# A change to a kernel

A Trainium2 kernel in raw Bass. Each change is traced through the code before it is run; then its result is given, and at the end why.

## The inputs

From the reference program:

~~~python
kernel_name = 'mk_decoder_postln_d2_seqx_r8_4c7071'
~~~

The reference program's inputs, by name, type and shape:

~~~text
x: float32 [8, 256, 128]
ctx_1024: float32 [8, 512, 128]
mask_BxS2_ff1: float32 [8, 512]
L0_attn_w_qkv: float32 [384, 128]
L0_attn_w_proj: float32 [128, 128]
L0_attn_b_proj: float32 [128]
L0_attn_rel_bias: float32 [257, 16]
L0_xattn_cos: float32 [512, 32]
L0_xattn_sin: float32 [512, 32]
L0_xattn_ln_lat_g: float32 [128]
L0_xattn_ln_lat_b: float32 [128]
L0_xattn_ln_ctx_g: float32 [128]
L0_xattn_ln_ctx_b: float32 [128]
L0_xattn_Wq: float32 [128, 1024]
L0_xattn_Wkv: float32 [128, 2048]
L0_xattn_Wo: float32 [1024, 128]
L0_xattn_bo: float32 [128]
L0_ffn_weight: float32 [128, 128]
L0_ffn_ln_gamma: float32 [128]
L0_ffn_ln_beta: float32 [128]
L1_attn_Wi: float32 [128, 128]
L1_attn_bi: float32 [128]
L1_attn_Ws: float32 [128, 128]
L1_attn_bs: float32 [128]
L1_attn_Wo: float32 [128, 128]
L1_attn_bo: float32 [128]
L1_attn_A: float32 [128, 128]
L1_attn_B: float32 [128, 128]
L1_attn_C: float32 [128, 128]
L1_xattn_wq: float32 [128, 128]
L1_xattn_wk: float32 [128, 128]
L1_xattn_wv: float32 [128, 128]
L1_xattn_ln_gamma: float32 [128]
L1_xattn_ln_beta: float32 [128]
L1_xattn_dense_w: float32 [128, 128]
L1_xattn_dense_b: float32 [128]
L1_ffn_weight: float32 [128, 128]
L1_ffn_bias: float32 [128]
~~~

## The kernel

This version passes the check below. Parts that the changes do not touch are left out, as marked.

~~~python
from collections import namedtuple
from contextlib import ExitStack
import numpy as np
import concourse.bass as bass
from concourse import mybir
F32 = mybir.dt.float32
F32R = mybir.dt.float32r
BF16 = mybir.dt.bfloat16
U32 = mybir.dt.uint32
ALU = mybir.AluOpType
ACT = mybir.ActivationFunctionType
AX_X = mybir.AxisListType.X
B, T, D = 8, 256, 128
S = 512
P = 128
QT = T // P
KB = S // P
NT = B * QT
H = 16
# ... lines 20 to 23 left out
DH = 64
HALF = DH // 2
# ... lines 26 to 37 left out
EPS_LN = 1e-5
# ... lines 39 to 45 left out
S_EXP = (range(10, 14), range(14, 19), range(19, 24), range(24, 29))
# ... lines 47 to 79 left out
def number_jobs():
    jobs, queries_done, keys_done, done, bank, last_of_bank = {}, [], [], {"act": 0, "dve": 0}, None, {}
    def add(key, kind, target, second):
# ... lines 83 to 102 left out
SELF_NORMS = 3
UNITS = 2 * PAIRS
HALVES = 2 * PAIRS
Z_FIRST = 512
# ... lines 107 to 109 left out
WINDOWS = T // WINDOW_STEPS
# ... lines 111 to 116 left out
        self.eng, self.sem, self.k = eng, sem, 0
    def link(self, instruction):
        self.k += 1
        instruction.then_inc(self.sem, 1)
        self.eng.wait_ge(self.sem, self.k)
def rows(ap, parts, offset, dims):
    return bass.AP(tensor=ap.tensor, offset=ap.offset + offset, ap=[list(parts)] + [list(d) for d in dims])
def decoder(nc, a, out):
    with ExitStack() as ctx:
        def sb(name, shape, dt=F32):
            return ctx.enter_context(nc.sbuf_tensor(name, shape, dt))
        def sem(name):
            return ctx.enter_context(nc.semaphore(name))
# ... lines 130 to 139 left out
        minus_half = sb("minus_half", [P, 8])
        minus_one = sb("minus_one", [P, 4])
        epsilons = sb("epsilons", [P, 3, 8])
# ... lines 143 to 180 left out
        row_rec = sb("row_rec", [P, QT, H, HD])
        rec_t = sb("rec_t", [P, T])
        xbp = sb("xbp", [P, QT, D])
        x1 = sb("x1", [P, QT, D])
        pt = sb("pt", [P, 2, 512])
        o0 = sb("o0", [P, T])
        ctx_t = sb("ctx_t", [P, S])
        cn = sb("cn", [P, KB, D])
        cn_raw = ctx_t
# ... lines 190 to 199 stand in the diff
        keep_pair = sb("keep_pair", [P, B, KB, 2])
        y = sb("y", [P, QT, D])
        lat = sb("lat", [P, QT, D])
        lat_raw = x_t
        lat_s = sb("lat_s", [P, 2, 2, T], F32R)
        k_cos = sb("k_cos", [P, S])
        k_sin = sb("k_sin", [P, S])
        kr = sb("kr", [P, 2, S])
        qh = sb("qh", [P, 2, T])
# ... lines 209 to 212 left out
        on = sb("on", [P, PAIRS, T])
        x2 = sb("x2", [P, NT, D])
# ... lines 215 to 220 left out
        x5 = prob1[:, 8:16, :].rearrange("p k (t d) -> p (k t) d", d=D)
# ... lines 222 to 227 left out
        f_all = v[:, :, :, :].rearrange("p g k c -> p (g k c)").rearrange("p (t d) -> p t d", d=D)
        x4 = f_all
        x4_rows = bias_mask[:, :, :].rearrange("p h c -> p (h c)")[:, 0:WINDOWS * D].rearrange("p (t d) -> p t d", d=D)
# ... lines 231 to 235 left out
        small = sb("small", [P, 16])
        den = sb("den", [P, H])
        (F_MAX, F_SUM, F_ALL, BETA, INV_BETA, F_INV, F_SCALE, Q_DOWN, Q_MAX, Q_SCALE, Q_INV) = (
# ... lines 239 to 241 left out
        peak = sb("peak", [P, 5])
        tail_bias = sb("tail_bias", [P, 8])
        scaled = prob0[:, :, :]
        scaled_down = prob[:, 1, :, :].rearrange("p k (t d) -> p (k t) d", d=D)
        level = f_all
# ... lines 247 to 286 left out
        dense_rstd = sem("dense_rstd")
        dense_normed = sem("dense_normed")
        dense_ready = sem("dense_ready")
        x5_ready = sem("x5_ready")
        x5_var = sem("x5_var")
        x5_rstd = sem("x5_rstd")
        x5_last = sem("x5_last")
        w_top_ready = sem("w_top_ready")
        w_top_full = sem("w_top_full")
        q_scale_ready = sem("q_scale_ready")
        scaled_ready = sem("scaled_ready")
        red_ready = sem("red_ready")
        ident16_ready = sem("ident16_ready")
        q8_ready = sem("q8_ready")
        x5b_ready = sem("x5b_ready")
        out_ready = sem("out_ready")
        consts_made = sem("consts_made")
        mask_ready = sem("mask_ready")
        first_in = sem("first_in")
        weights_in = sem("weights_in")
        ctx_cols_in = sem("ctx_cols_in")
        scratch_out = sem("scratch_out")
        bias_in = sem("bias_in")
        x_in = sem("x_in")
        ctx_in = sem("ctx_in")
        a_full = sem("a_full")
        a_free = sem("a_free")
        d_full = sem("d_full")
        d_free = sem("d_free")
        var_ready = sem("var_ready")
        rstd_ready = sem("rstd_ready")
# ... lines 318 to 357 left out
        out_done = sem("out_done")
# ... lines 359 to 372 left out
        def _(sp):
            loads = {first_in: 0, weights_in: 0, ctx_cols_in: 0}
            def load(dst, src, slow=False, signal=weights_in):
                loads[signal] += 1
                sp.dma_start(dst, src, allow_slow_non_contiguous=slow).then_inc(signal, 16)
# ... lines 378 to 389 left out
            sp.dma_start(xb[:, :, :], a["x"][0].rearrange("(k p) d -> p k d", p=P)).then_inc(x_in, 16)
            sp.dma_start(cb[:, :, :], a["ctx_1024"][0].rearrange("(k p) d -> p k d", p=P)).then_inc(ctx_in, 16)
# ... lines 392 to 396 left out
            sp.wait_ge(d_free, 2)
            sp.dma_start(scratch, rel_row).then_inc(scratch_out, 16)
            row("L1_xattn_ln_gamma", l1_g)
            row("L1_xattn_ln_beta", l1_b)
            sp.wait_ge(scratch_out, 16)
            sp.dma_start(bias_mask[:, :, :], rows(scratch, (1, P), 0, [(SCRATCH, H), (1, BAND)])).then_inc(bias_in, 16)
# ... lines 403 to 418 left out
            def load_next(b, src):
                sp.wait_ge(a_free, n(b, ACT_JOBS, SETUP_A + A_X + 1))
                sp.wait_ge(xbp_ready, n(b, 1, 1))
                sp.dma_start(xb[:, :, :], a["x"][src].rearrange("(k p) d -> p k d", p=P)).then_inc(x_in, 16)
                sp.wait_ge(a_free, n(b, ACT_JOBS, SETUP_A + A_CTX + 1))
                sp.wait_ge(cn_ready, n(b, 1, 1))
                sp.dma_start(cb[:, :, :], a["ctx_1024"][src].rearrange("(k p) d -> p k d", p=P)).then_inc(ctx_in, 16)
            for b in range(1, B):
                load_next(b - 1, b)
            sp.wait_ge(y_full, B - 1)
            for k, name in ((M_WI, "L1_attn_Wi"), (M_WS, "L1_attn_Ws"), (M_WO, "L1_attn_Wo"), (M_A, "L1_attn_A"),
                            (M_B, "L1_attn_B"), (M_C, "L1_attn_C"), (M_FFN0, "L0_ffn_weight"),
                            (M_FFN1, "L1_ffn_weight")):
                sp.dma_start(mats[:, k, :], a[name]).then_inc(mats_in, 16)
            x4_of_batch = x4_dram.rearrange("k (i b) d -> b k i d", b=B)
            for k in range(1, WINDOWS + 2):
                if k - 1 < WINDOWS:
                    sp.wait_ge(x4_ready, k)
                    sp.dma_start(x4_dram[k - 1], x4[:, k - 1, :]).then_inc(x4_out, 16)
                if k >= 2:
                    w = k - 2
                    sp.wait_ge(att_ready, w + 1)
                    sp.dma_start(att_dram[w], att[:, w, :]).then_inc(att_out, 16)
                    sp.wait_ge(att_out, 16 * (w + 1))
                    sp.wait_ge(mixed_in, 16 * w)
                    sp.dma_start(mixed[:, w, :].rearrange("p (i e) -> p i e", e=HD),
                                 rows(att_dram, (HD, P), w * P * D, [(B * D, WINDOW_STEPS), (1, HD)]),
                                 allow_slow_non_contiguous=True).then_inc(mixed_in, 16)
                if k - 1 < WINDOWS:
# ... lines 448 to 457 stand in the diff
            link = chain.link
            g = nc.gpsimd
            g.memset(ones[:, :], 1.0)
            g.memset(minus_half[:, :], -0.5)
            g.memset(minus_one[:, :], -1.0)
            for k, eps in enumerate(EPSILONS):
                g.memset(epsilons[:, k, :], eps)
            g.memset(ident[:, :], 0.0)
            g.memset(head_mask[:, :], 1.0)
# ... lines 467 to 477 left out
            g.tensor_tensor(mask_of_8[:, :], head_mask[:, 0:H // 2], head_mask[:, H // 2:H],
                            ALU.add).then_inc(mask_ready, 1)
            pool.wait_ge(mask_ready, 1)
            def rstd_of(before, k, count, eps, half=0, ready=var_ready, done=rstd_ready):
                tiles = slice(4 * half, 4 * half + count)
                pool.wait_ge(ready, before + k + 1)
                link(g.tensor_tensor(var_eps[:, tiles], mv[:, tiles, 1],
                                     epsilons[:, EPSILONS.index(eps), tiles], ALU.add))
                g.tensor_tensor(rstd[:, tiles], var_eps[:, tiles], minus_half[:, tiles],
                                ALU.pow).then_inc(done, 1)
            def scale_and_bias(before):
                scale, bias = act_scale[:, 0, :], act_bias[:, :]
                pool.wait_ge(var_ready, before + 1)
                link(g.tensor_tensor(var_eps[:, 4:8], mv[:, 4:8, 1], epsilons[:, 0, 4:8], ALU.add))
                link(g.tensor_tensor(scale, var_eps[:, 4:8], minus_half[:, 4:8], ALU.pow))
                link(g.tensor_tensor(bias, mv[:, 4:8, 0], scale, ALU.mult))
                g.tensor_tensor(bias, bias, minus_one[:, :], ALU.mult).then_inc(rstd_ready, 1)
            def self_attention(b, slot, norms, after=True):
                if slot == S_X:
# ... lines 497 to 499 left out
                    g.tensor_tensor(xbp[:, :, :], xb[:, :, :], b_proj[:, :].unsqueeze(1).broadcast_to([P, QT, D]),
                                    ALU.add).then_inc(xbp_ready, 1)
                if slot == S_CTX:
                    scale_and_bias(norms)
                if slot in S_KV_SCALE:
                    half = S_KV_SCALE.index(slot)
                    scale = act_scale[:, 1 + half, :]
                    if half == 0:
                        if b == 0:
                            pool.wait_ge(weights_in, 16 * SETUP_LOADS)
                            g.tensor_tensor(kv_factor[:, :, :, 1], keep[:, :, :], keep[:, :, :], ALU.mult)
                            g.tensor_copy(keep_pair[:, :, :, 0], keep[:, :, :])
                            link(g.tensor_tensor(keep_pair[:, :, :, 1], keep[:, :, :], keep[:, :, :], ALU.mult))
# ... lines 513 to 516 left out
                    link(g.tensor_tensor(var_eps[:, 4:8], mv[:, 4:8, 1], epsilons[:, EPSILONS.index(1e-6), 4:8], ALU.add))
                    link(g.tensor_tensor(scale, var_eps[:, 4:8], minus_half[:, 4:8], ALU.pow))
                    g.tensor_tensor(scale, scale,
                                    kv_factor[:, b, 2 * half:2 * half + 2, :].rearrange("p k t -> p (k t)"),
                                    ALU.mult).then_inc(kv_scale_ready, 1)
                if slot in S_AFFINE:
# ... lines 523 to 525 left out
                    row, op = (l1_g, ALU.mult) if first else (l1_b, ALU.add)
# ... lines 527 to 531 left out
                if slot == S_PROJ:
                    rstd_of(norms, 1, QT, EPS_LN)
                if slot == S_X1:
                    rstd_of(norms, 2, QT, EPS_LN)
                    pool.wait_ge(x1_ready, n(b, 1, 1))
                    x2_b = x2[:, bass.ds(b * QT, QT), :]
                    g.tensor_tensor(x2_b, x1[:, :, :], b_wo[:, :].unsqueeze(1).broadcast_to([P, QT, D]),
                                    ALU.add).then_inc(x1p_ready, 1)
            def rotate(key):
                pool.wait_ge(p_free["dve"], KEYS_DONE[key])
                g.tensor_tensor(kr[:, key % 2, :], k_cos[:, :], k_sin[:, :], ALU.add).then_inc(kr_ready, 1)
# ... lines 543 to 547 left out
            def batch(b, last=False):
                for p in range(PAIRS):
                    pair = n(b, PAIRS, p)
                    def slots(lo, hi):
                        for i in range(lo, hi if not last else lo):
# ... lines 553 to 558 left out
                    link(g.tensor_tensor(psum[:, p % 2, :], pp[:, 0, :], pp[:, 1, :], ALU.add))
                    pool.wait_ge(clamped, 2 * pair + 2)
                    link(g.tensor_tensor(psum[:, p % 2, :], psum[:, p % 2, :], pp[:, 2, :], ALU.add))
                    slots(2, 4)
                    g.tensor_tensor(psum[:, p % 2, :], psum[:, p % 2, :], pp[:, 3, :],
                                    ALU.add).then_inc(psum_ready, 1)
# ... lines 565 to 567 left out
                    if p == 0 and b >= 1:
                        rstd_of(b - 1, 0, QT, EPS_LN, ready=y_var_ready, done=y_rstd_ready)
# ... lines 570 to 573 left out
            rstd_of(B - 1, 0, QT, EPS_LN, ready=y_var_ready, done=y_rstd_ready)
# ... lines 575 to 578 left out
            for k in range(4):
                rstd_of(norms, k, 4, 1e-3, half=k % 2)
            for k in range(4):
                rstd_of(norms + 4, k, 4, EPS_LN, half=k % 2)
            def rstd_of_window(at, eps, var, done, count):
                pool.wait_ge(var, count)
                link(g.tensor_tensor(var_eps[:, at:at + 1], mv[:, at, 1:2], epsilons[:, EPSILONS.index(eps), 0:1],
                                     ALU.add))
                g.tensor_tensor(rstd[:, at:at + 1], var_eps[:, at:at + 1], minus_half[:, 0:1],
                                ALU.pow).then_inc(done, 1)
            def scale_dense(k):
                rstd_of_window(W_DENSE, 1e-6, dense_var, dense_rstd, k + 1)
            def finish_dense(k):
                pool.wait_ge(dense_normed, k + 1)
                link(g.tensor_tensor(mixed[:, k, :], mixed[:, k, :], l1_g[:, :], ALU.mult))
                g.tensor_tensor(mixed[:, k, :], mixed[:, k, :], l1_b[:, :], ALU.add).then_inc(dense_ready, 1)
            for k in range(1, WINDOWS + 1):
                rstd_of_window(W_X4, EPS_LN, x4_var, x4_rstd, k)
# ... lines 597 to 599 left out
                if k >= 4:
                    finish_dense(k - 4)
            def add_bias(k):
                part = slice(4 * k, 4 * k + 4)
                pool.wait_ge(x5_ready, k + 1)
                if k == 3:
                    pool.wait_ge(x5_last, 1)
                g.tensor_tensor(x2[:, part, :], x5[:, part, :], b_ffn[:, :].unsqueeze(1).broadcast_to([P, 4, D]),
                                ALU.add).then_inc(x5b_ready, 1)
            late = norms + 8
            def affine_of(k, count=4):
                at = slice(4 * (k % 2), 4 * (k % 2) + count)
                pool.wait_ge(var_ready, late + k + 1)
                if 2 <= k < 6:
                    pool.wait_ge(x5_ready, k - 1)
                if k >= 6:
                    pool.wait_ge(out_ready, k - 5)
                link(g.tensor_tensor(var_eps[:, at], mv[:, at, 1], epsilons[:, 0, at], ALU.add))
                link(g.tensor_tensor(rstd[:, at], var_eps[:, at], minus_half[:, at], ALU.pow))
                link(g.tensor_tensor(tail_bias[:, at], mv[:, at, 0], rstd[:, at], ALU.mult))
                g.tensor_tensor(tail_bias[:, at], tail_bias[:, at], minus_one[:, 0:count], ALU.mult).then_inc(rstd_ready, 1)
            affine_of(0)
            scale_dense(13)
# ... lines 623 to 639 stand in the diff
            act.wait_ge(mask_ready, 1)
            act.wait_ge(a_full, 1)
            s.activation(sin_t[:, :], bank_a[:, :], ACT.Identity, scale=sign[:, 0:1]).then_inc(a_free, 1)
            def evacuate(b, job, dst, src, free=True, **kw):
                act.wait_ge(a_full, n(b, ACT_JOBS, SETUP_A + job + 1))
                i = s.activation(dst, src, ACT.Identity, **kw)
                if free:
                    i.then_inc(a_free, 1)
            def apply_norm(norms):
                act.wait_ge(rstd_ready, norms + 1)
                for i in range(KB):
                    last = s.activation(cn[:, i, :], cb[:, i, :], ACT.Identity, scale=act_scale[:, 0, i:i + 1],
                                        bias=act_bias[:, i:i + 1])
                return last
            def self_attention(b, slot, norms):
                if slot == S_CTX_NORM:
                    apply_norm(norms).then_inc(cn_ready, 1)
                if slot in S_KV_OUT:
# ... lines 658 to 661 left out
                    for i in range(4):
                        dst = (k1[:, 2 * half + i // 2, :], v1[:, 2 * half + i // 2, 0:D])[i % 2]
                        last = s.activation(dst, bank_d[:, i * D:(i + 1) * D], ACT.Identity,
                                            scale=act_scale[:, 1 + half, i:i + 1])
# ... lines 666 to 673 left out
                if slot in S_MASKED:
# ... lines 675 to 677 left out
                    for jj in HEAD_PAIRS[at:at + 2]:
                        s.activation(km[:, jj, :], k0[:, :], ACT.Identity,
                                     scale=mask_of_8[:, jj:jj + 1]).then_inc(km_ready, 1)
                for j in range(G):
                    if slot in S_EXP[j]:
                        i, count = S_EXP[j].index(slot), len(S_EXP[j])
# ... lines 684 to 686 left out
                        for qt, g in heads[i * 8 // count:(i + 1) * 8 // count]:
# ... lines 688 to 691 left out
                        if i == count - 1:
# ... lines 693 to 698 left out
                if slot == S_LAT:
                    by_feature = dict(scale=cols[:, LAT_G:LAT_G + 1], bias=cols[:, LAT_B:LAT_B + 1])
                    evacuate(b, A_LAT, lat_raw[:, :], bank_a[:, 0:T], free=False, **by_feature)
                    s.activation(lat_s[:, b % 2, 0, :], bank_a[:, 0:T], ACT.Identity, **by_feature).then_inc(a_free, 1)
                if slot == S_CN:
                    if b == 0:
                        act.wait_ge(ctx_cols_in, 16 * 2)
                    by_feature = dict(scale=cols[:, CTX_G:CTX_G + 1], bias=cols[:, CTX_B:CTX_B + 1])
                    evacuate(b, A_CN, cn_raw[:, :], bank_a[:, :], free=False, **by_feature)
                    s.activation(cn_s[:, b % 2, 0, :], bank_a[:, :], ACT.Identity, **by_feature).then_inc(a_free, 1)
            def values(job, half):
                act.wait_ge(p_full, job.full)
                s.activation(v[:, job.target % 2, 2 * half:2 * half + 2, :],
                             prep_bank[job.bank].rearrange("p (k c) -> p k c", k=2),
                             ACT.Identity).then_inc(p_free["act"], 1)
            def queries(job):
                act.wait_ge(p_full, job.full)
                s.activation(qh[:, job.target % 2, :], prep_bank[job.bank][:, 0:T],
                             ACT.Identity).then_inc(p_free["act"], 1)
            def split_weights():
# ... lines 719 to 725 left out
                s.activation(wv_s[:, 0, :], wkv_nat[:, INNER:2 * INNER], ACT.Identity).then_inc(weights_high, 1)
# ... lines 727 to 733 left out
            def batch(b, last=False):
                for p in range(PAIRS):
                    pair = n(b, PAIRS, p)
                    def exps(u):
# ... lines 738 to 740 left out
                        s.activation(prob[:, p % 2, 2 * u:2 * u + 2, :].rearrange("p k (h q) -> p h k q", h=2),
                                     sc[:, 0:2, :].rearrange("p h (k q) -> p h k q", k=2), ACT.Exp,
                                     scale=DH ** -0.5).then_inc(exp_done, 1)
                    def slots(lo, hi):
                        for i in range(lo, hi if not last else lo):
# ... lines 746 to 769 left out
            def late(job, dst, src, **kw):
                act.wait_ge(ta_full, job)
                s.activation(dst, src, ACT.Identity, **kw).then_inc(ta_free, 1)
            late(1, tail[:, 0:3, :].rearrange("p k d -> p (k d)"), bank_a[:, 0:3 * D])
            for k in range(4):
                late(2 + k, f_t[:, 512 * k:512 * k + 512], bank_a[:, :], scale=cols[:, FFN_G:FFN_G + 1],
                     bias=cols[:, FFN_B:FFN_B + 1])
            for k in range(4):
                late(6 + k, x3_t.rearrange("p (t b) -> p b t", b=B)[:, 2 * k:2 * k + 2, :],
# ... lines 779 to 784 left out
            def copies(k, i):
                if i == 6 and 0 <= k - 2 < WINDOWS:
                    act.wait_ge(att_t_full, k - 1)
                    s.activation(att_t, ob[:, 0:P], ACT.Identity).then_inc(att_t_ready, 1)
                if i == 8 and 0 <= k - 1 < WINDOWS:
                    act.wait_ge(x4_t_full, k)
                    s.activation(x4_t, bank_a[:, 0:P], ACT.Identity).then_inc(x4_t_ready, 1)
                if i == 12 and 0 <= k - 3 < WINDOWS:
                    act.wait_ge(mixed_t_full, k - 2)
                    s.activation(mixed_t, bank_a[:, 0:P], ACT.Identity).then_inc(mixed_t_ready, 1)
# ... lines 795 to 798 left out
            def apply_affine(k, dst, src, count, ready):
                act.wait_ge(rstd_ready, late_norms + k + 1)
                for i in range(count):
                    at = 4 * (k % 2) + i
                    last = s.activation(dst[:, i, :], src[:, i, :], ACT.Identity, scale=rstd[:, at:at + 1],
                                        bias=tail_bias[:, at:at + 1])
                last.then_inc(ready, 1)
            def normalize_x5(k, count=4):
                part = slice(4 * k, 4 * k + count)
                apply_affine(k, x5[:, part, :], x4_rows[:, part, :], count, x5_ready)
            def scale_x5(k):
                part = slice(4 * k, 4 * k + 4)
# ... lines 811 to 817 stand in the diff
                act.wait_ge(ta_full, 10 + k)
                s.activation(q8_t[:, :], bank_a[:, 0:256].bitcast(BF16), ACT.Identity).then_inc(ta_free, 1)
            def normalize_last(k):
                part = slice(4 * k, 4 * k + 4)
                apply_affine(4 + k, f_all[:, part, :], x2[:, part, :], 4, out_ready)
            for i in (6, 8, 12):
                copies(WINDOWS, i)
            copies(WINDOWS + 1, 6)
            normalize_x5(0)
            copies(WINDOWS + 1, 12)
# ... lines 828 to 846 stand in the diff
            link = chain.link
            w = nc.vector
            for block_row in range(4):
                lo = HALF * block_row
                w.memset(sign[lo:lo + HALF, :], 1.0 if block_row % 2 == 1 else -1.0)
            dve.wait_ge(first_in, 16 * FIRST_LOADS)
            for t in range(2):
                w.tensor_copy(trig_rep[:, t], trig_nat[:, t].unsqueeze(2).broadcast_to([P, KB, 4, HALF]))
            w.memset(rel_row, MASKED).then_inc(trig_ready, 1)
# ... lines 856 to 863 left out
            for half in range(2):
                w.bn_stats(stats[:, half, :], w_l1kv[:, half * D:(half + 1) * D])
            link(w.memset(stats[:, 2, 0:1], 0.0))
            for half in range(2):
                w.bn_aggr(mv[:, half, :], stats[:, half, :])
            link(w.memset(stats[:, 2, 0:1], 0.0))
            for half in range(2):
                tile = w_l1kv[:, half * D:(half + 1) * D]
                last = w.tensor_scalar(tile, tile, mv[:, half, 0:1], None, ALU.subtract)
            last.then_inc(kv_centred, 1)
            def band_of(h, count):
                band = bias_mask[:, h, 0:count]
                return bass.AP(tensor=band.tensor, offset=band.offset + count - 1, ap=[list(band.ap[0]), [-1, count]])
            def measure(tiles, half=0, ready=var_ready):
                for i, tile in enumerate(tiles):
                    last = w.bn_stats(stats[:, 4 * half + i, :], tile)
                link(last)
                for i in range(len(tiles)):
                    last = w.bn_aggr(mv[:, 4 * half + i, :], stats[:, 4 * half + i, :])
                last.then_inc(ready, 1)
            def statistics(before, k, tiles):
                measure(tiles)
                dve.wait_ge(rstd_ready, before + k + 1)
            def normalize(dsts, tiles, half=0):
                for i, (dst, tile) in enumerate(zip(dsts, tiles)):
                    at = 4 * half + i
                    last = w.tensor_scalar(dst, tile, mv[:, at, 0:1], rstd[:, at:at + 1], ALU.subtract, ALU.mult)
                return last
            def in_turns(count, first_part, second_part):
                for k in range(count + 1):
                    if k < count:
# ... lines 895 to 899 left out
            def tiles_of(t, count):
                return [t[:, i, :] for i in range(count)]
            def self_attention(b, slot, norms):
                if slot == S_CTX:
# ... lines 904 to 906 left out
                    measure(tiles_of(cb, KB), 1)
                if slot == S_Q:
                    bank_ready(b, D_Q)
                    w.tensor_scalar(q0[:, :], bank_d[:, 0:T], HD ** -0.5, None, ALU.mult).then_inc(d_free, 1)
                if slot == S_V:
                    bank_ready(b, D_V)
                    for t in range(QT):
                        last = w.tensor_tensor(vm[:, t],
                                               bank_d2[:, t * D:(t + 1) * D].unsqueeze(1).broadcast_to([P, G, D]),
                                               quad_mask[:, :, :], ALU.mult)
                    last.then_inc(d_free, 1)
                if slot in S_SCORE:
                    at = S_SCORE.index(slot)
                    bank_ready(b, D_SCORE + at)
                    for h, bank in ((HEAD_PAIRS[at], bank_d), (HEAD_PAIRS[at] + H // 2, bank_d2)):
                        g, j = divmod(h, G)
                        w.tensor_tensor_reduce(prob0[:, h, :], bank[:, 0:P], band_of(h, P), 1.0, 0.0, ALU.add, ALU.max,
                                               row_max[:, 0, j, g:g + 1])
                        last = w.tensor_tensor_reduce(prob1[:, h, WINDOW:T], bank[:, P:P + BAND], band_of(h, BAND),
                                                      1.0, 0.0, ALU.add, ALU.max, row_max[:, 1, j, g:g + 1])
                    last.then_inc(d_free, 1)
                    if at % 2 == 1:
                        dve.wait_ge(d_free, n(b, DVE_JOBS, SETUP_D + D_SCORE + at + 1))
                        w.tensor_scalar(neg_max[:, :, j, :], row_max[:, :, j, :], -1.0, None,
                                        ALU.mult).then_inc(neg_ready, 1)
# ... lines 932 to 937 left out
                if slot == S_RELU:
                    dve.wait_ge(kv_ready, n(b, 1, 1))
                    w.tensor_scalar(k1[:, :, :], k1[:, :, :], 0.0, 1e-6, ALU.max, ALU.add).then_inc(k1_ready, 1)
# ... lines 941 to 946 left out
                if slot == S_DIVIDE:
                    dve.wait_ge(o0_full, n(b, 1, 1))
                    dve.wait_ge(a_free, n(b, ACT_JOBS, SETUP_A + A_REC + 1))
                    w.tensor_tensor(o0[:, :], o0_bank[:, 0:T], rec_t[:, :], ALU.mult).then_inc(o0_ready, 1)
                if slot == S_PROJ:
                    bank_ready(b, D_PROJ)
                    dve.wait_ge(xbp_ready, n(b, 1, 1))
                    w.tensor_tensor(y[:, :, :],
                                    bank_d[:, 0:QT * D].rearrange("p (q d) -> p q d", q=QT), xbp[:, :, :],
                                    ALU.add).then_inc(d_free, 1)
                    dve.wait_ge(d_free, n(b, DVE_JOBS, SETUP_D + D_PROJ + 1))
                    measure(tiles_of(y, QT))
                if slot == S_X1:
                    dve.wait_ge(rstd_ready, norms + 2)
                    normalize(tiles_of(x1, QT), tiles_of(y, QT)).then_inc(x1_ready, 1)
                    dve.wait_ge(x1_ready, n(b, 1, 1))
                    measure(tiles_of(x1, QT))
                if slot == S_LATN:
                    dve.wait_ge(rstd_ready, norms + 3)
                    normalize(tiles_of(lat, QT), tiles_of(x1, QT)).then_inc(lat_ready, 1)
                if slot == S_KV_SUM:
# ... lines 968 to 970 left out
                    w.scalar_tensor_tensor(out=kv_sums[:, b, 0:D], in0=l1_b[:, :], scalar=kv_sums[:, b, D + 1:D + 2],
                                           in1=kv_sums[:, b, 0:D], op0=ALU.mult, op1=ALU.add).then_inc(d_free, 1)
                if slot == S_LAT:
                    dve.wait_ge(a_free, n(b, ACT_JOBS, SETUP_A + A_LAT + 1))
                    w.tensor_tensor(lat_s[:, b % 2, 1, :], lat_raw[:, :], lat_s[:, b % 2, 0, :].bitcast(F32),
                                    ALU.subtract).then_inc(lat_split, 1)
                if slot == S_CN:
                    dve.wait_ge(a_free, n(b, ACT_JOBS, SETUP_A + A_CN + 1))
                    w.tensor_tensor(cn_s[:, b % 2, 1, :], cn_raw[:, :], cn_s[:, b % 2, 0, :].bitcast(F32),
                                    ALU.subtract).then_inc(cn_split, 1)
            def keys(job, key, part):
                dve.wait_ge(p_full, job.full)
                bank = prep_bank[job.bank][:, :]
                if part == "a":
                    if key >= 1:
                        dve.wait_ge(kr_ready, key)
                    w.tensor_tensor(k_cos[:, :], bank, cos_t[:, :], ALU.mult).then_inc(p_free["dve"], 1)
                else:
                    w.tensor_tensor(k_sin[:, :], bank, sin_t[:, :], ALU.mult).then_inc(p_free["dve"], 1)
            def split_weights():
# ... lines 991 to 998 left out
                w.tensor_tensor(wv_s[:, 1, :], wkv_nat[:, INNER:2 * INNER], wv_s[:, 0, :].bitcast(F32),
                                ALU.subtract).then_inc(weights_split, 1)
# ... lines 1001 to 1010 left out
            def attended(pair):
# ... lines 1012 to 1019 left out
                w.tensor_tensor(on[:, p, :], bank[:, 0:T], o_rec[:, :], ALU.mult).then_inc(on_ready, 1)
            def add_output(b):
                dve.wait_ge(x1p_ready, b + 1)
                dve.wait_ge(y_full, b + 1)
                w.tensor_tensor(y[:, :, :], ob[:, 0:QT * D].rearrange("p (q d) -> p q d", q=QT),
                                x2[:, b * QT:(b + 1) * QT, :], ALU.add).then_inc(y_free, 1)
                dve.wait_ge(y_free, b + 1)
                measure(tiles_of(y, QT), 0, y_var_ready)
            def normalize_output(b):
# ... lines 1029 to 1031 left out
                w.tensor_copy(x2[:, b * QT:(b + 1) * QT, :], x1[:, :, :]).then_inc(x2_ready, 1)
# ... lines 1033 to 1075 left out
            def normalize_f(k):
                dve.wait_ge(rstd_ready, base_norms + k + 1)
                normalize(f_tiles(f_all, k), f_tiles(x2, k), k % 2).then_inc(f_ready, 1)
# ... lines 1079 to 1081 left out
            w.tensor_reduce(cell(F_SUM), mats[:, M_FFN0, :], AX_X, ALU.add,
                            apply_absolute_value=True).then_inc(red_ready, 1)
            dve.wait_ge(td_full, 1)
            w.tensor_scalar(cell(BETA), bank_d[:, 0:1], 1.0 / (D * D), None, ALU.mult).then_inc(td_free, 1)
# ... lines 1086 to 1099 left out
            for k in range(4):
                dve.wait_ge(ta_free, 2 + k)
                last = w.tensor_reduce(cell(F_MAX + k), f_t[:, 512 * k:512 * k + 512], AX_X, ALU.max,
                                       apply_absolute_value=True)
            link(last)
            w.tensor_reduce(cell(Q_MAX), cell(F_MAX, 4), AX_X, ALU.max).then_inc(red_ready, 1)
            dve.wait_ge(td_full, 4)
            w.tensor_reduce(diag2[0:1, 0:1], bank_d[0:1, 0:P], AX_X, ALU.max).then_inc(td_free, 1)
# ... lines 1108 to 1112 left out
            for k in range(4):
                part = f_t[:, 512 * k:512 * k + 512]
                link(w.tensor_scalar(part, part, QB, cell(F_INV), ALU.mult, ALU.mult))
                limit = float(np.float32(QB - 1e-5))
                w.tensor_scalar(part, part, -limit, limit, ALU.max, ALU.min).then_inc(f_quantized, 1)
            pre3 = (t4, k_cos[:, :].rearrange("p (t d) -> p t d", d=D))
            def add_product(k):
                dve.wait_ge(td_full, 6 + k)
                w.scalar_tensor_tensor(out=pre3[k % 2], in0=bank_d[:, :].rearrange("p (t d) -> p t d", d=D),
                                       scalar=cell(F_SCALE), in1=x2[:, 4 * k:4 * k + 4, :], op0=ALU.mult,
                                       op1=ALU.add).then_inc(td_free, 1)
                dve.wait_ge(td_free, 6 + k)
                measure(tiles_of(pre3[k % 2], 4), k % 2)
            def normalize_x3(k):
                if k >= 1:
                    dve.wait_ge(ta_full, 5 + k)
                dve.wait_ge(rstd_ready, base_norms + 4 + k + 1)
                normalize(tiles_of(t4b, 4), tiles_of(pre3[k % 2], 4), k % 2).then_inc(x3_ready, 1)
# ... lines 1131 to 1133 left out
            w.tensor_tensor(kvm.rearrange("p b (h d) -> p b h d", d=HD),
                            kv_sums[:, 0:B, 0:D].rearrange("p b (h d) -> p b h d", d=HD), hm,
                            ALU.mult).then_inc(kvm_ready, 1)
            def measure_window(at, tile, ready):
                link(w.bn_stats(stats[:, at, :], tile))
                w.bn_aggr(mv[:, at, :], stats[:, at, :]).then_inc(ready, 1)
            def normalize_window(at, dst, tile):
                return w.tensor_scalar(dst, tile, mv[:, at, 0:1], rstd[:, at:at + 1], ALU.subtract, ALU.mult)
            def rectify_queries(k):
# ... lines 1143 to 1145 left out
                link(w.tensor_scalar(q1_t, bank_a[:, 0:P], cols[:, L1_G:L1_G + 1], cols[:, L1_B:L1_B + 1], ALU.mult,
                                     ALU.add))
                link(w.tensor_scalar(q1_t, q1_t, 0.0, 1e-6, ALU.max, ALU.add))
                key_sums = kv_sums[:, :, D].unsqueeze(1).broadcast_to([P, WINDOW_STEPS, B])
                w.tensor_tensor(k_weighed.rearrange("p (i b) -> p i b", b=B), q1_t.rearrange("p (i b) -> p i b", b=B),
                                key_sums, ALU.mult).then_inc(q1_ready, 1)
            def divide_attended(k):
                dve.wait_ge(att_full, k + 1)
                link(w.tensor_scalar(den[:, :], ob[:, P:P + H], 1e-6, None, ALU.add))
                link(w.reciprocal(den[:, :], den[:, :]))
                w.tensor_tensor(att[:, k, :].rearrange("p (h e) -> p h e", e=HD),
                                ob[:, 0:P].rearrange("p (h e) -> p h e", e=HD),
                                den[:, :].unsqueeze(2).broadcast_to([P, H, HD]), ALU.mult).then_inc(att_ready, 1)
# ... lines 1159 to 1161 left out
            def normalize_dense(k):
                dve.wait_ge(dense_rstd, k + 1)
                normalize_window(W_DENSE, mixed[:, k, :], bank_d2[:, 0:D]).then_inc(dense_normed, 1)
            def round8(dst, src, lev, scale):
                link(w.tensor_scalar(src, src, scale, None, ALU.mult))
                link(w.tensor_scalar(lev.bitcast(U32), src.bitcast(U32), 0x7F800000, None, ALU.bitwise_and))
                link(w.tensor_scalar(lev, lev, FP8_MIN_NORMAL, FP8_ROUND, ALU.max, ALU.mult))
                link(w.tensor_tensor(src, src, lev, ALU.add))
                return w.tensor_tensor(dst, src, lev, ALU.subtract)
            w.tensor_reduce(w_top[:, :], mats[:, M_FFN1, :], AX_X, ALU.max,
                            apply_absolute_value=True).then_inc(w_top_ready, 1)
            dve.wait_ge(w_top_full, 1)
            w.tensor_reduce(diag2[0:1, 1:2], ob[0:1, 0:P], AX_X, ALU.max).then_inc(w_top_ready, 1)
            dve.wait_ge(w_top_full, 2)
            link(w.tensor_scalar(cell(Q_SCALE + 1), ob[:, P:P + 1], 1e-12, None, ALU.max))
            link(w.reciprocal(cell(Q_SCALE + 1), cell(Q_SCALE + 1)))
            link(w.tensor_scalar(cell(Q_SCALE + 1), cell(Q_SCALE + 1), FP8_MAX, None, ALU.mult))
            round8(w8[:, 0, :], mats[:, M_FFN1, :], w_round, cell(Q_SCALE + 1)).then_inc(w_top_ready, 1)
            for k in range(1, WINDOWS + 1):
# ... lines 1181 to 1192 left out
                if k >= 4:
                    normalize_dense(k - 4)
# ... lines 1195 to 1199 left out
            late = B * SELF_NORMS + 8
            def add_rows(k, count=4):
                part = slice(4 * k, 4 * k + count)
                if k == 0:
                    dve.wait_ge(x4_rows_in, 16 * WINDOWS)
                if k >= 2:
                    dve.wait_ge(rstd_ready, late + k - 1)
                dve.wait_ge(dense_ready, 4 * k + count)
                link(w.tensor_tensor(x4_rows[:, part, :], x4_rows[:, part, :], mixed[:, part, :], ALU.add))
                measure(tiles_of(x4_rows[:, part, :], count), k % 2)
            def find_peak(k, count=4):
                dve.wait_ge(x5_ready, k + 1)
                return w.tensor_reduce(peak[:, k:k + 1], x5[:, 4 * k:4 * k + count, :], mybir.AxisListType.XY, ALU.max,
                                       apply_absolute_value=True)
            end = WINDOWS - 1
            rectify_queries(end)
            add_rows(0)
            divide_attended(end)
            measure_dense(13)
            add_rows(1)
# ... lines 1220 to 1242 stand in the diff
            w.tensor_reduce(diag2[0:1, 2:3], bank_d[0:1, 0:P], AX_X, ALU.max).then_inc(td_free, 1)
            dve.wait_ge(td_full, job + 1)
            link(w.tensor_scalar(cell(Q_SCALE), bank_d[:, 0:1], 1e-12, None, ALU.max))
            link(w.reciprocal(cell(Q_SCALE), cell(Q_SCALE)))
            w.tensor_scalar(cell(Q_DOWN), cell(Q_SCALE), FP8_MAX / SHIFT, None, ALU.mult)
            w.tensor_scalar(cell(Q_SCALE), cell(Q_SCALE), FP8_MAX, None, ALU.mult).then_inc(q_scale_ready, 1)
            dve.wait_ge(q_scale_ready, 1)
            link(w.tensor_tensor(cell(Q_INV), cell(Q_SCALE), cell(Q_SCALE + 1), ALU.mult))
            link(w.reciprocal(cell(Q_INV), cell(Q_INV)))
            w.tensor_scalar(cell(Q_INV), cell(Q_INV), -SHIFT, None, ALU.mult).then_inc(td_free, 1)
# ... lines 1253 to 1262 stand in the diff
            def add_last(k):
                part = slice(4 * k, 4 * k + 4)
                res = x2[:, part, :]
                if k == 0:
                    dve.wait_ge(td_free, job + 1)
                dve.wait_ge(x5b_ready, k + 1)
                dve.wait_ge(td_full, job + 2 + k)
# ... lines 1270 to 1277 stand in the diff
            quantize(2)
            add_last(1)
# ... lines 1280 to 1285 stand in the diff
            def turn(out_ap, in_ap):
                return nc.tensor.transpose(out_ap, in_ap, ident[0:in_ap.shape[0], 0:in_ap.shape[0]])
            pe.wait_ge(first_in, 16 * FIRST_LOADS)
            pe.wait_ge(consts_made, 1)
            for k in range(4):
                last = turn(bank_d[:, k * P:(k + 1) * P], w_nat[:, k, :])
            last.then_inc(d_full, 1)
            pe.wait_ge(d_free, 1)
            pe.wait_ge(trig_ready, 1)
            turn(bank_d[0:H, 0:WINDOW + 1], rel).then_inc(d_full, 1)
# ... lines 1296 to 1308 left out
            def self_attention(b, slot):
# ... lines 1310 to 1314 left out
                def weigh_values(t):
                    a_job(A_TURN + t + 1)
                    if t == 0 and b >= 1:
                        engine, count = last_o0_job(b - 1)
                        pe.wait_ge(p_free[engine], count)
                    for i, (qt, j, kt, g) in enumerate(jobs[t]):
# ... lines 1321 to 1420 left out
            def prep_of(job):
                if job.before is not None:
                    engine, count = job.before
                    pe.wait_ge(p_free[engine], count)
# ... lines 1425 to 1465 left out
            def values_of(pair):
# ... lines 1467 to 1472 left out
                for kb in range(KB):
                    if kb % 2 == 0:
                        pe.wait_ge(clamped, 2 * pair + kb // 2 + 1)
                    for h in range(2):
                        lo = P * (q % 2) + DH * h
# ... lines 1478 to 1567 left out
            mm(bank_d[:, 0:1], ones[:, :], small[:, F_SUM:F_SUM + 1], start=True, stop=True).then_inc(td_full, 1)
# ... lines 1569 to 1584 left out
            turn(bank_d[0:1, 0:P], small[:, Q_MAX:Q_MAX + 1]).then_inc(td_full, 1)
# ... lines 1586 to 1625 left out
            def z_third(part, third):
                lo = Z_FIRST + P * part
# ... lines 1628 to 1751 left out
            turn(bank_d[0:1, 0:P], small[:, Q_MAX:Q_MAX + 1]).then_inc(td_full, 1)
# ... lines 1753 to 1792 left out
~~~

## The check

Each version is built for the chip and then run in the instruction-level simulator with its race detector on. The run must end, and the outputs must be finite and agree with the reference within bounds. A version can fail by a data race, a semaphore race, a deadlock, NaN or inf, wrong values, a read of memory that it has not written, or a refusal by the build. The simulator fills memory that was never written with NaN and refuses most reads of bytes that still belong to an earlier tile. The race detector takes semaphore waits and drains, with what follows from them, as order. Queue order serves between TensorE's matmuls and transposes, except in the row-tile case below; on another engine it does not order a compute instruction's write after an earlier compute instruction's read, whatever the distance. It also counts as data races, when nothing orders them, two engines on one PSUM bank and 32-partition quadrant, reads included; two matmuls from different row tiles of one tiling mode into one bank and quadrant; and two Pool instructions in which different Q7 cores both read or both write the same 16 partitions, the cores being counted from each operand's start partition. A wait on an engine's compute instruction covers its earlier compute instructions. Most reads of SBUF or PSUM bytes last written under another tensor's name are refused, padding included.

## Change 1, to the kernel above

~~~diff
--- before.py
+++ after.py
@@ -190,10 +190,10 @@
         cn_s = sb("cn_s", [P, 2, 2, S], F32R)
         k1 = sb("k1", [P, KB, D])
         v1 = sb("v1", [P, KB, D + 2])
-        stats = sb("stats", [P, 11, 6])
-        mv = sb("mv", [P, 11, 2])
-        var_eps = sb("var_eps", [P, 11])
-        rstd = sb("rstd", [P, 11])
+        stats = sb("stats", [P, 15, 6])
+        mv = sb("mv", [P, 15, 2])
+        var_eps = sb("var_eps", [P, 15])
+        rstd = sb("rstd", [P, 15])
         act_scale = sb("act_scale", [P, 3, 4])
         act_bias = sb("act_bias", [P, 4])
         kv_factor = sb("kv_factor", [P, B, KB, 2])
@@ -448,10 +448,10 @@
                     sp.wait_ge(x4_out, 16 * k)
                     sp.dma_start(x4_rows[k - 1:P:H, :, :], x4_of_batch[:, k - 1]).then_inc(x4_rows_in, 16)
             out_rows = out.rearrange("b (h n) d -> (b h) n d", h=H)
-            for k in range(4):
+            for k, part in enumerate((slice(0, 4), slice(4, 8), slice(8, 12), slice(12, 14), slice(14, 16))):
                 sp.wait_ge(out_ready, k + 1)
-                sp.dma_start(out_rows[:, 4 * k:4 * k + 4, :], f_all[:, 4 * k:4 * k + 4, :]).then_inc(out_done, 16)
-            sp.wait_ge(out_done, 64)
+                sp.dma_start(out_rows[:, part, :], f_all[:, part, :]).then_inc(out_done, 16)
+            sp.wait_ge(out_done, 16 * 5)
         @block.gpsimd
         def _(pool):
             chain = Chain(pool, pool_chain)
@@ -623,17 +623,21 @@
             affine_of(1)
             finish_dense(13)
             scale_dense(14)
+            finish_dense(14)
             affine_of(2)
-            finish_dense(14)
-            add_bias(0)
-            affine_of(3, count=3)
             scale_dense(15)
             rstd_of_window(W_X4, EPS_LN, x5_var, x5_rstd, 1)
-            add_bias(1)
-            add_bias(2)
-            add_bias(3)
+            pool.wait_ge(x5_ready, 2)
+            rstd_of(late, 3, 3, EPS_LN, half=1)
             for k in range(4):
+                add_bias(k)
+            for k in range(3):
                 affine_of(4 + k)
+            for k in range(2):
+                tiles = slice(11 + 2 * k, 13 + 2 * k)
+                pool.wait_ge(var_ready, late + 8 + k)
+                link(g.tensor_tensor(var_eps[:, tiles], mv[:, tiles, 1], epsilons[:, 0, 0:2], ALU.add))
+                g.tensor_tensor(rstd[:, tiles], var_eps[:, tiles], minus_half[:, 0:2], ALU.pow).then_inc(rstd_ready, 1)
         @block.scalar
         def _(act):
             s = nc.scalar
@@ -811,7 +815,8 @@
                 if k == 0:
                     act.wait_ge(q_scale_ready, 1)
                     act.wait_ge(x5_ready, 4)
-                s.activation(scaled[:, part, :], x5[:, part, :], ACT.Identity, scale=small[:, Q_SCALE:Q_SCALE + 1])
+                s.activation(scaled[:, part, :], x5[:, part, :], ACT.Identity,
+                             scale=small[:, Q_SCALE:Q_SCALE + 1]).then_inc(scaled_ready, 1)
                 s.activation(scaled_down[:, part, :], x5[:, part, :], ACT.Identity,
                              scale=small[:, Q_DOWN:Q_DOWN + 1]).then_inc(scaled_ready, 1)
             def copy_q8(k):
@@ -828,19 +833,17 @@
             normalize_x5(1)
             copies(WINDOWS + 2, 12)
             normalize_x5(2)
-            normalize_x5(3, count=3)
             scale_x5(0)
             scale_x5(1)
             copy_q8(0)
             scale_x5(2)
             copy_q8(1)
             scale_x5(3)
+            copy_q8(2)
             normalize_last(0)
-            copy_q8(2)
+            copy_q8(3)
             normalize_last(1)
-            copy_q8(3)
             normalize_last(2)
-            normalize_last(3)
         @block.vector
         def _(dve):
             chain = Chain(dve, dve_chain)
@@ -1220,23 +1223,27 @@
             normalize_dense(13)
             find_peak(0)
             measure_dense(14)
+            dve.wait_ge(dense_rstd, 15)
+            normalize_dense(14)
             add_rows(2)
-            normalize_dense(14)
             find_peak(1)
             w.tensor_tensor(x4_rows[:, end, :], x4_rows[:, end, :], l1_b[:, :], ALU.add)
-            add_rows(3, count=3)
             measure_dense(end)
-            find_peak(2)
             dve.wait_ge(dense_rstd, WINDOWS)
             link(normalize_window(W_DENSE, mixed[:, end, :], bank_d2[:, 0:D]))
             link(w.tensor_tensor(mixed[:, end, :], mixed[:, end, :], l1_g[:, :], ALU.mult))
             link(w.tensor_tensor(x4_rows[:, end, :], x4_rows[:, end, :], mixed[:, end, :], ALU.add))
             measure_window(W_X4, x4_rows[:, end, :], x5_var)
-            find_peak(3, count=3)
+            add_rows(3, count=3)
             dve.wait_ge(x5_rstd, 1)
             normalize_window(W_X4, x5[:, end, :], x4_rows[:, end, :]).then_inc(x5_last, 1)
+            find_peak(2)
             dve.wait_ge(x5_last, 1)
-            link(w.tensor_reduce(peak[:, 4:5], x5[:, end, :], AX_X, ALU.max, apply_absolute_value=True))
+            w.tensor_reduce(peak[:, 4:5], x5[:, end, :], AX_X, ALU.max, apply_absolute_value=True)
+            dve.wait_ge(rstd_ready, late + 4)
+            normalize(tiles_of(x5[:, 12:15, :], 3), tiles_of(x4_rows[:, 12:15, :], 3), 1).then_inc(x5_ready, 1)
+            find_peak(3, count=3)
+            link(w.memset(den[:, 0:1], 0.0))
             w.tensor_reduce(cell(Q_MAX), peak[:, :], AX_X, ALU.max).then_inc(red_ready, 1)
             job = 10
             dve.wait_ge(td_full, job)
@@ -1253,10 +1260,11 @@
             def quantize(k):
                 part = slice(4 * k, 4 * k + 4)
                 lev, low = level[:, part, :], scaled_down[:, part, :]
-                dve.wait_ge(scaled_ready, k + 1)
+                dve.wait_ge(scaled_ready, 2 * k + 1)
                 link(w.tensor_scalar(lev.bitcast(U32), scaled[:, part, :].bitcast(U32), 0x7F800000, 0x00400000,
                                      ALU.bitwise_and, ALU.bitwise_or))
                 smallest = 1.5 * FP8_MIN_NORMAL
+                dve.wait_ge(scaled_ready, 2 * k + 2)
                 link(w.scalar_tensor_tensor(out=low, in0=lev, scalar=smallest, in1=low, op0=ALU.max, op1=ALU.add))
                 w.scalar_tensor_tensor(out=q8[:, part, :], in0=lev, scalar=smallest, in1=low, op0=ALU.max,
                                        op1=ALU.subtract).then_inc(q8_ready, 1)
@@ -1270,8 +1278,9 @@
                 w.scalar_tensor_tensor(out=res, in0=bank_d[:, :].rearrange("p (t d) -> p t d", d=D),
                                        scalar=cell(Q_INV), in1=res, op0=ALU.mult, op1=ALU.add).then_inc(td_free, 1)
                 dve.wait_ge(td_free, job + 2 + k)
-                dve.wait_ge(rstd_ready, late + 3 + k)
-                measure(tiles_of(res, 4), k % 2)
+                if k < 3:
+                    dve.wait_ge(rstd_ready, late + 3 + k)
+                    measure(tiles_of(res, 4), k % 2)
             quantize(0)
             quantize(1)
             add_last(0)
@@ -1280,6 +1289,22 @@
             quantize(3)
             add_last(2)
             add_last(3)
+            def measure_tiles(lo, at):
+                for i in range(2):
+                    last = w.bn_stats(stats[:, at + i, :], x2[:, lo + i, :])
+                link(last)
+                for i in range(2):
+                    last = w.bn_aggr(mv[:, at + i, :], stats[:, at + i, :])
+                last.then_inc(var_ready, 1)
+            measure_tiles(12, 11)
+            measure_tiles(14, 13)
+            for k in range(2):
+                dve.wait_ge(rstd_ready, late + 8 + k)
+                for i in range(2):
+                    at, tile = 11 + 2 * k + i, 12 + 2 * k + i
+                    last = w.tensor_scalar(f_all[:, tile, :], x2[:, tile, :], mv[:, at, 0:1], rstd[:, at:at + 1],
+                                           ALU.subtract, ALU.mult)
+                last.then_inc(out_ready, 1)
         @block.tensor
         def _(pe):
             mm = nc.tensor.matmul
~~~

### Trace

1. The diff, hunk by hunk.
 - `stats`, `mv`, `var_eps`, `rstd` grow from 11 to 15 slots.
 - SP stores five parts of `f_all` (4, 4, 4, 2, 2 tiles) on `out_ready` 1 to 5, then waits `out_done` 80.
 - Pool moves `finish_dense(14)` up, replaces `affine_of(3)` by `rstd_of(late, 3, 3, EPS_LN, half=1)`, drops `affine_of(7)` and adds two rstd computations on slots 11:13 and 13:15.
 - ACT adds a `scaled_ready` increment per part, drops `normalize_x5(3)` and `normalize_last(3)`, and moves `copy_q8(2)` and `copy_q8(3)`.
 - DVE reorders the dense tail, normalizes `x5[:, 12:15]` and increments `x5_ready`.
 - `quantize` waits on 2k+1 and 2k+2.
 - `add_last(3)` loses its measure. `measure_tiles` and two DVE normalizations that increment `out_ready` are added.

2. Storage. Slots 11 to 14 lie past every slot that could be used before. The growth is (24+8+4+4)*4 = 160 bytes per partition, which is small. `epsilons[:, 0, 0:2]` and `minus_half[:, 0:2]` match two tiles. All new Pool operands are in SBUF, so the Trainium skill's PSUM rule for GpSimd is respected.

3. Does the dense reorder deadlock? Pool runs `scale_dense(14)` after DVE's `measure_dense(14)`, giving `dense_rstd` 15. DVE then runs `normalize_dense(14)`, giving `dense_normed` 15, and `finish_dense(14)` gives `dense_ready` 15. DVE's `add_rows(2)` needs `dense_ready` 12 and `rstd_ready` late+1, both earlier. `affine_of(2)` needs `var_ready` late+3 from `add_rows(2)`, and `x5_ready` 1. `find_peak(1)` needs ACT's second `x5_ready`, after late+2. No cycle appears in the printed lines. `measure_dense` itself is left out. Its bn_stats and bn_aggr for window `end` come after links in `add_rows(2)`, which cover `normalize_dense(14)`'s read of `mv`.

4. Is slot half 1 reused safely? `add_rows(3, count=3)` waits `rstd_ready` late+2, so `affine_of(1)` has read `mv[:, 4:8]`. It also waits `dense_ready` 15. It raises `var_ready` to late+4. Pool first waits `x5_ready` 2, so ACT's `normalize_x5(1)` has read `rstd[:, 4:8]`. Then `rstd_of` waits late+3+1 and raises `rstd_ready` to late+4. DVE waits exactly `late + 4` before normalizing. Closed.

5. `x5_ready` now has two incrementing engines. ACT makes 1, 2, 3 and DVE makes 4. Could DVE's land before ACT's third? DVE runs `find_peak(2)` first, whose line is `dve.wait_ge(x5_ready, k + 1)` with k=2. That holds DVE until ACT has made all three. Its own increment is therefore ordered last. `find_peak(3)` and ACT's `act.wait_ge(x5_ready, 4)` mean the right data, and DVE's `x5_last` write is waited for before that normalization.

6. Peak reduction. Columns 0 to 4 of `peak` are written without links, but `link(w.memset(den[:, 0:1], 0.0))` comes after them. A wait on that instruction covers the earlier ones, so the `Q_MAX` reduction reads finished values. `den` was last read in `divide_attended(end)`, with many DVE waits since.

7. `scaled_ready`. Both increments of a part come from ACT. For k=0 the waits are 1 and 2, for k=1 they are 3 and 4, for k=3 they are 7 and 8. The first covers `scaled`, the second `scaled_down`. One engine supplies all eight.

8. Late counts. `rstd_ready`: late+1 to +3 are affine 0, 1, 2; +4 is `rstd_of`; +5 to +7 are affine 4, 5, 6; +8 and +9 are the new pairs. `var_ready`: +1 to +4 from `add_rows`, +5 to +7 from `add_last(0..2)`, +8 and +9 from `measure_tiles`. Pool waits `late + 8 + k`, which fits. DVE waits `rstd_ready` late+8 and late+9, which also fits. `affine_of(5)` waits `x5_ready` 4, so DVE has finished with `rstd[:, 4:7]`. `affine_of(6)` waits `out_ready` 1 before writing half 0 again.

9. ACT's new order: `copy_q8(2)` precedes `normalize_last(0)` and `copy_q8(3)` precedes `normalize_last(1)`. `copy_q8(3)` waits `ta_full` 13, fed by DVE's `quantize(3)`. DVE reaches it through `add_last(1)`, which needs `rstd_ready` late+4. DVE never waits on `out_ready`. No cycle.

10. `out_ready` also has two incrementing engines now. ACT makes three through `normalize_last(0..2)` and DVE makes two. Is DVE's first ordered after ACT's third? Before it, DVE waits `dve.wait_ge(rstd_ready, late + 8 + k)`, for k=0 late+8. Pool's late+8 follows `affine_of(6)`, whose `pool.wait_ge(out_ready, k - 5)` asks for `out_ready` 1. So only ACT's first increment is ordered before DVE's.

11. Is there another edge from `normalize_last(1)` or `(2)` to DVE's tail? Those ACT groups wait `rstd_ready` late+6 and late+7 and signal only `out_ready`. After `affine_of(6)` Pool waits only `var_ready` late+8, which comes from `measure_tiles(12, 11)` on DVE. That follows `add_last(3)`, whose waits are `x5b_ready`, `td_full` and `td_free`. The PE transpose for part 3 feeds `copy_q8(3)`, which ACT issues before `normalize_last(1)`. So neither of ACT's last two increments is behind any wait that DVE passes.

12. Effect at SP. Its third trip waits `sp.wait_ge(out_ready, 3)` and stores `f_all[:, 8:12]`. The value 3 can be ACT, ACT, DVE, with `normalize_last(2)` still writing tiles 8 to 11. Likewise value 2 can be ACT, DVE. Value 4 can be three from ACT and one from DVE, or two and two. In the old code all four increments came from ACT. The separation of the engines does not remove the missing order.

13. Final `measure_tiles`. `x2` tiles 12 to 15 are written by `add_last(3)`, and `dve.wait_ge(td_free, job + 2 + k)` precedes them. The stats slots are fresh and linked. `f_all` 12:16 was read by `quantize(3)`, completed before those waits. These accesses hold.

14. Weighing: steps 2 to 9 and 13 close. Steps 10 to 12 leave increments of one semaphore by ACT and DVE unordered against each other, with SP waits that different increments can meet. An unordered store of `f_all` follows from the same gap, but the semaphore itself is the root and should be reported first. The forecast is a semaphore race on `out_ready`.

Verdict before the run: it fails with a semaphore race (chance of passing: 6 in 100).

### Result

The version failed with a semaphore race.

~~~text
SemaphoreRace: DVE (I-6649) increments semaphore 151:out_ready from 3 to 4 and is not ordered after SP (I-286)'s wait for it >= 2, which can be met by Activation (I-3724) (incremented it to 2) and also by this update: on hardware the wait may pass after either.
~~~

## Trying a fix

Step 10 found it. DVE's first tail increment takes `out_ready` from 3 to 4, yet nothing orders it after ACT's second, which met SP's wait for 2. The repair tried orders it after ACT's third; one DVE wait does so and keeps both engines' work.

~~~diff
--- before.py
+++ after.py
@@ -1299,4 +1299,5 @@
             measure_tiles(12, 11)
             measure_tiles(14, 13)
+            dve.wait_ge(out_ready, 3)
             for k in range(2):
                 dve.wait_ge(rstd_ready, late + 8 + k)
~~~

With the wait, the increments to 4 and 5 follow all three from ACT, so SP's waits for 1 to 3 count only ACT's. The new risk is a deadlock, but ACT's third needs `rstd_ready` late+7, which rests on `add_last(2)`, before the wait on DVE; `copy_q8(3)` needs only `quantize(3)`, also earlier. No count changes. A data race in the left-out PE lines that this fault hid is the remaining doubt. Chance of passing: 90 in 100.

The patched version passed the check.

The run confirms that the wait removes the race and brings no deadlock in the simulator; the patched version was not run on a chip. The patch cures the fault. It gives up the overlap of DVE's last two normalizations with ACT's groups. The forecast's "`copy_q8(3)` needs only `quantize(3)`" is too narrow: it waits for `ta_full` 13, which left-out PE lines raise.

## Why change 1 failed

The rule comes from the check's order of semaphore updates: an increment that a wait does not count is safe when it is ordered after the wait, or after the increments that the wait counted. Before the change `normalize_last(0..3)` on ACT alone raised this semaphore.

A chip could be harmed (not run). The Trainium skill's architecture page says that engines synchronize only through semaphores, so SP could store `f_all[:, 4:8]` or `f_all[:, 8:12]` before ACT has written it.

The trace in hindsight. Steps 10 and 11 decided it. Step 12 lists the mix "value 2 can be ACT, DVE", which belongs to the wait that the message names. Recounted: `rstd_ready` late+1 to late+9, `var_ready` late+1 to late+9, `scaled_ready` 1 to 8, `ta_full` 13 for `copy_q8(3)`, and 160 bytes of growth all hold. Step 5 rightly cleared `x5_ready`: `find_peak(2)` gives there the kind of order that the patch adds for `out_ready`. Step 3 rests partly on the left-out `measure_dense`, and step 9 on left-out PE lines; the pass of the patched version supports both in the simulator. Step 9's "DVE never waits on `out_ready`" was true of the failing version; the patched version adds such a wait and still ends.

To carry over. When part of a stage moves to another engine that raises the same semaphore, check each wait against each increment that it does not count: the increment must be ordered after the wait or after the increments that the wait counted. Here the order after ACT's first increment alone left SP's waits for 2, 3 and 4 open.
